# First full kernel for one vision-tower layer: patch embedding, selective-scan mixer, and top-2 mixture of experts with routed tiles

A Trainium2 kernel in raw Bass, reviewed for correctness before it was run.

## The reference

~~~python
import numpy as np
import jax
import jax.numpy as jnp
def _softmax(x, axis=-1):
    return jax.nn.softmax(x, axis=axis)
def _gelu(x):
    return jax.nn.gelu(x, approximate=True)
def _silu(x):
    return jax.nn.silu(x)
def _sigmoid(x):
    return jax.nn.sigmoid(x)
def _layernorm(x, axis=-1, eps=1e-05):
    m = jnp.mean(x, axis=axis, keepdims=True)
    v = jnp.var(x, axis=axis, keepdims=True)
    return (x - m) / jnp.sqrt(v + eps)
def _scatter_add(tgt, idx, src, axis=0):
    return tgt.at[idx].add(src)
def _segment_sum(src, seg, n):
    return jax.ops.segment_sum(src, seg, n)
kernel_name = 'mk_vit_tower_d1_tok_img768_r4_e5d518'
def setup_inputs(seed: int=0):
    np.random.seed(seed)
    _w = jnp.asarray
    def _rec_inputs():
        import jax
        import jax.numpy as jnp
        _rk = jax.random.key(seed)
        x = -0.000125008 + 0.999885 * jax.random.normal(jax.random.fold_in(_rk, 1), (16, 2, 128, 128), jnp.float32)
        return x
    x = _rec_inputs()
    def _L0_tok_setup():
        import jax, jax.numpy as jnp
        import numpy as np
        PATCH = 16
        def _patchify(x, p):
            B, C, H, W = x.shape
            nh, nw = (H // p, W // p)
            patch_dim = C * p * p
            x = x.reshape(B, C, nh, p, nw, p)
            x = jnp.transpose(x, (0, 1, 2, 4, 3, 5))
            return x.reshape(B, -1, patch_dim)
        key = jax.random.key(seed)
        k1, k2, k3, k4 = jax.random.split(key, 4)
        B, C, H, W = (64, 2, 128, 128)
        dim = 192
        num_patches = H // PATCH * (W // PATCH)
        patch_dim = C * PATCH * PATCH
        x = jax.random.normal(k1, (B, C, H, W), dtype=jnp.float32)
        proj_w = jax.random.normal(k2, (dim, patch_dim), dtype=jnp.float32) * 0.02
        proj_b = jax.random.normal(k3, (dim,), dtype=jnp.float32) * 0.02
        pos_emb = jax.random.normal(k4, (1, num_patches, dim), dtype=jnp.float32) * 0.02
        return {'x': x, 'proj_w': proj_w, 'proj_b': proj_b, 'pos_emb': pos_emb}
    _L0_tok_all = _L0_tok_setup()
    _L0_tok_in = {k: v for k, v in _L0_tok_all.items() if k in ('proj_w', 'proj_b', 'pos_emb')}
    del _L0_tok_all
    def _L0_attn_setup():
        import jax, jax.numpy as jnp
        import numpy as np
        def silu(x):
            return x * jax.nn.sigmoid(x)
        key = jax.random.key(seed)
        ks = jax.random.split(key, 12)
        B, S, Dm = (2, 512, 192)
        I, N, R, K = (384, 16, 48, 4)
        s = 0.02
        return {'input_states': jax.random.normal(ks[0], (B, S, Dm), jnp.float32), 'in_proj_w': jax.random.normal(ks[1], (2 * I, Dm), jnp.float32) * s, 'conv_w': jax.random.normal(ks[2], (I, 1, K), jnp.float32) * s, 'conv_b': jax.random.normal(ks[3], (I,), jnp.float32) * s, 'x_proj_w': jax.random.normal(ks[4], (R + 2 * N, I), jnp.float32) * s, 'dt_proj_w': jax.random.normal(ks[5], (I, R), jnp.float32) * s, 'dt_proj_b': jax.random.normal(ks[6], (I,), jnp.float32) * s, 'A_log': jax.random.normal(ks[7], (I, N), jnp.float32) * 0.5, 'D': jax.random.normal(ks[8], (I,), jnp.float32) * s, 'out_proj_w': jax.random.normal(ks[9], (Dm, I), jnp.float32) * s, 'alpha': jax.random.uniform(ks[10], (I,), jnp.float32), 'feature_gating': jax.random.uniform(ks[11], (I,), jnp.float32)}
    _L0_attn_all = _L0_attn_setup()
    _L0_attn_in = {k: v for k, v in _L0_attn_all.items() if k in ('in_proj_w', 'conv_w', 'conv_b', 'x_proj_w', 'dt_proj_w', 'dt_proj_b', 'A_log', 'D', 'out_proj_w', 'alpha', 'feature_gating')}
    del _L0_attn_all
    def _L0_ffn_setup():
        import jax, jax.numpy as jnp
        import numpy as np
        DIM = 192
        HID = 512
        E = 8
        TOP_K = 2
        def _ffn(t, a, b, c):
            return jax.nn.silu(t @ a.T) * (t @ c.T) @ b.T
        key = jax.random.key(seed)
        ks = jax.random.split(key, 9)
        s = 0.02
        return {'x': jax.random.normal(ks[0], (2, 256, DIM), dtype=jnp.float32), 'gate_w': jax.random.normal(ks[1], (E, DIM), dtype=jnp.float32) * s, 'w1': jax.random.normal(ks[2], (E, HID, DIM), dtype=jnp.float32) * s, 'w2': jax.random.normal(ks[3], (E, DIM, HID), dtype=jnp.float32) * s, 'w3': jax.random.normal(ks[4], (E, HID, DIM), dtype=jnp.float32) * s, 'ws1': jax.random.normal(ks[5], (HID, DIM), dtype=jnp.float32) * s, 'ws2': jax.random.normal(ks[6], (DIM, HID), dtype=jnp.float32) * s, 'ws3': jax.random.normal(ks[7], (HID, DIM), dtype=jnp.float32) * s}
    _L0_ffn_all = _L0_ffn_setup()
    _L0_ffn_in = {k: v for k, v in _L0_ffn_all.items() if k in ('gate_w', 'w1', 'w2', 'w3', 'ws1', 'ws2', 'ws3')}
    del _L0_ffn_all
    return {'x': x, 'L0_tok_proj_w': _L0_tok_in['proj_w'], 'L0_tok_proj_b': _L0_tok_in['proj_b'], 'L0_tok_pos_emb': _L0_tok_in['pos_emb'], 'L0_attn_in_proj_w': _L0_attn_in['in_proj_w'], 'L0_attn_conv_w': _L0_attn_in['conv_w'], 'L0_attn_conv_b': _L0_attn_in['conv_b'], 'L0_attn_x_proj_w': _L0_attn_in['x_proj_w'], 'L0_attn_dt_proj_w': _L0_attn_in['dt_proj_w'], 'L0_attn_dt_proj_b': _L0_attn_in['dt_proj_b'], 'L0_attn_A_log': _L0_attn_in['A_log'], 'L0_attn_D': _L0_attn_in['D'], 'L0_attn_out_proj_w': _L0_attn_in['out_proj_w'], 'L0_attn_alpha': _L0_attn_in['alpha'], 'L0_attn_feature_gating': _L0_attn_in['feature_gating'], 'L0_ffn_gate_w': _L0_ffn_in['gate_w'], 'L0_ffn_w1': _L0_ffn_in['w1'], 'L0_ffn_w2': _L0_ffn_in['w2'], 'L0_ffn_w3': _L0_ffn_in['w3'], 'L0_ffn_ws1': _L0_ffn_in['ws1'], 'L0_ffn_ws2': _L0_ffn_in['ws2'], 'L0_ffn_ws3': _L0_ffn_in['ws3']}
def reference(x, L0_tok_proj_w, L0_tok_proj_b, L0_tok_pos_emb, L0_attn_in_proj_w, L0_attn_conv_w, L0_attn_conv_b, L0_attn_x_proj_w, L0_attn_dt_proj_w, L0_attn_dt_proj_b, L0_attn_A_log, L0_attn_D, L0_attn_out_proj_w, L0_attn_alpha, L0_attn_feature_gating, L0_ffn_gate_w, L0_ffn_w1, L0_ffn_w2, L0_ffn_w3, L0_ffn_ws1, L0_ffn_ws2, L0_ffn_ws3):
    import jax
    import jax.numpy as jnp
    def _L0_tok_ref(x, proj_w, proj_b, pos_emb):
        import jax, jax.numpy as jnp
        import numpy as np
        PATCH = 16
        def _patchify(x, p):
            B, C, H, W = x.shape
            nh, nw = (H // p, W // p)
            patch_dim = C * p * p
            x = x.reshape(B, C, nh, p, nw, p)
            x = jnp.transpose(x, (0, 1, 2, 4, 3, 5))
            return x.reshape(B, -1, patch_dim)
        patches = _patchify(x, PATCH)
        out = jnp.einsum('bnp,dp->bnd', patches, proj_w) + proj_b
        return out + pos_emb
    def _L0_attn_ref(input_states, in_proj_w, conv_w, conv_b, x_proj_w, dt_proj_w, dt_proj_b, A_log, D, out_proj_w, alpha, feature_gating):
        import jax, jax.numpy as jnp
        import numpy as np
        def silu(x):
            return x * jax.nn.sigmoid(x)
        Bsz, S, _ = input_states.shape
        I, N = A_log.shape
        R = dt_proj_w.shape[1]
        K = conv_w.shape[-1]
        proj = jnp.einsum('bsd,ed->bse', input_states, in_proj_w)
        hidden, gate = jnp.split(proj.transpose(0, 2, 1), 2, axis=1)
        h = jax.lax.conv_general_dilated(hidden, conv_w, window_strides=(1,), padding=[(K - 1, 0)], dimension_numbers=('NCH', 'OIH', 'NCH'), feature_group_count=I)
        h = silu(h + conv_b[None, :, None])
        ssm_p = jnp.einsum('bis,ei->bse', h, x_proj_w)
        ts, Bm, Cm = jnp.split(ssm_p, [R, R + N], axis=-1)
        dt = jax.nn.softplus(jnp.einsum('bsr,ir->bsi', ts, dt_proj_w) + dt_proj_b)
        dt = dt.transpose(0, 2, 1)
        dt = dt.at[:, :, -1].multiply(alpha[None, :])
        A = -jnp.exp(A_log.astype(jnp.float32))
        dA = jnp.exp(A[None, :, None, :] * dt[:, :, :, None])
        dBu = dt[:, :, :, None] * Bm[:, None, :, :] * h[:, :, :, None]
        def step(state, xs):
            dA_t, dBu_t, C_t = xs
            state = dA_t * state + dBu_t
            y = jnp.einsum('bin,bn->bi', state, C_t)
            return (state, y)
        init = jnp.zeros((Bsz, I, N), input_states.dtype)
        _, ys = jax.lax.scan(step, init, (dA.transpose(2, 0, 1, 3), dBu.transpose(2, 0, 1, 3), Cm.transpose(1, 0, 2)))
        y = ys.transpose(1, 2, 0)
        y = (y + h * D[None, :, None]) * silu(gate)
        y = y.at[:, :, -1].multiply(feature_gating[None, :])
        return jnp.einsum('bis,di->bsd', y, out_proj_w)
    def _L0_ffn_ref(x, gate_w, w1, w2, w3, ws1, ws2, ws3):
        import jax, jax.numpy as jnp
        import numpy as np
        DIM = 192
        HID = 512
        E = 8
        TOP_K = 2
        def _ffn(t, a, b, c):
            return jax.nn.silu(t @ a.T) * (t @ c.T) @ b.T
        B, S, D = x.shape
        xf = x.reshape(-1, D)
        T = xf.shape[0]
        logits = xf @ gate_w.T
        scores = jax.nn.softmax(logits, axis=-1)
        topk_w, topk_idx = jax.lax.top_k(scores, TOP_K)
        topk_w = topk_w / (topk_w.sum(-1, keepdims=True) + 1e-20)
        cw = jnp.zeros((T, E), xf.dtype).at[jnp.arange(T)[:, None], topk_idx].add(topk_w)
        y = jnp.zeros_like(xf)
        for e in range(E):
            y = y + cw[:, e:e + 1] * _ffn(xf, w1[e], w2[e], w3[e])
        y = y + _ffn(xf, ws1, ws2, ws3)
        return y.reshape(B, S, D)
    h = _L0_tok_ref(x, L0_tok_proj_w, L0_tok_proj_b, L0_tok_pos_emb)
    h = h + _L0_attn_ref(_layernorm(h, axis=-1), L0_attn_in_proj_w, L0_attn_conv_w, L0_attn_conv_b, L0_attn_x_proj_w, L0_attn_dt_proj_w, L0_attn_dt_proj_b, L0_attn_A_log, L0_attn_D, L0_attn_out_proj_w, L0_attn_alpha, L0_attn_feature_gating)
    h = h + _L0_ffn_ref(_layernorm(h, axis=-1), L0_ffn_gate_w, L0_ffn_w1, L0_ffn_w2, L0_ffn_w3, L0_ffn_ws1, L0_ffn_ws2, L0_ffn_ws3)
    return h
_drawn_inputs = setup_inputs
def setup_inputs(seed=0):
    import zlib
    import numpy as np
    out = dict(_drawn_inputs(seed))
    spreads = {}
    factors = {'L0_attn_in_proj_w': 8.0,
     'L0_attn_conv_w': 8.0,
     'L0_attn_conv_b': 8.0,
     'L0_attn_x_proj_w': 8.0,
     'L0_attn_dt_proj_w': 8.0,
     'L0_attn_dt_proj_b': 8.0,
     'L0_attn_A_log': 8.0,
     'L0_attn_D': 64.0,
     'L0_attn_out_proj_w': 8.0,
     'L0_attn_alpha': 8.0,
     'L0_attn_feature_gating': 8.0,
     'L0_ffn_gate_w': 8.0,
     'L0_ffn_w1': 8.0,
     'L0_ffn_w2': 8.0,
     'L0_ffn_w3': 8.0,
     'L0_ffn_ws1': 8.0,
     'L0_ffn_ws2': 8.0,
     'L0_ffn_ws3': 8.0}
    for name, (base, spread) in spreads.items():
        noise = np.random.default_rng([zlib.crc32(name.encode()), seed]).standard_normal(out[name].shape)
        drawn = base * np.exp(spread * noise) if base else spread * noise
        out[name] = jnp.asarray(drawn.astype(out[name].dtype))
    for name, factor in factors.items():
        out[name] = (out[name] * factor).astype(out[name].dtype)
    return out
~~~

## The kernel

A first version; none has passed the check yet.

The kernel runs the whole layer on one core with hand-placed semaphores. The host lays out patches and weights. The device then does patch projection, layer norm, in-projection, causal convolution, and a scan over four quads of states with double-buffered decay and input rings. For the expert stage it ranks tokens by expert with matmul prefix sums, scatters them into 128-row tiles, and runs a software-pipelined loop over 8 shared and 24 routed tiles. Results are gathered and combined with the top-2 weights. Experts 2 to 7 are loaded late into the memory that the scan rings used, so that everything fits in SBUF.

~~~python
import numpy as np
import concourse.bass as bass
import concourse.mybir as mybir
from concourse.alu_op_type import AluOpType as ALU
from contextlib import ExitStack
F32 = mybir.dt.float32
I32 = mybir.dt.int32
U32 = mybir.dt.uint32
ACT = mybir.ActivationFunctionType
AX = mybir.AxisListType
B, C_IN, IMG, PATCH = 16, 2, 128, 16
S = (IMG // PATCH) ** 2
D = 192
DA, DB = 128, D - 128
PD = C_IN * PATCH * PATCH
PK = PD // 128
T = B * S
TT = T // 128
G = 2
GT = T // G
GB = B // G
TPG = TT // G
I = 384
IC = I // 128
N = 16
R = 48
K = 4
NQ = 4
Q = N // NQ
E = 8
HID = 512
HC = HID // 128
SLOT_TILES = 2 * T // 128 + E
TILES = TT + SLOT_TILES
EPS = 1e-5
PARAMS = K + 1 + 1 + N + 1 + 1 + 1
P_CW, P_CB, P_DTB, P_A, P_D, P_ALPHA, P_FG = 0, K, K + 1, K + 2, K + 2 + N, K + 3 + N, K + 4 + N
def program(nc, xT_d, projT_d, projb_d, pos_d, inT_d, par_d, xpT_d, dtT_d, outT_d, gateT_d, w13T_d, w2T_d, out_d):
    ctx = ExitStack()
    with ctx:
        def sb(name, shape, dt=F32):
            return ctx.enter_context(nc.sbuf_tensor(name, shape, dt))
        def sem(name):
            return ctx.enter_context(nc.semaphore(name))
        bc_d = nc.dram_tensor("bc_scratch", [2, G * N, GT], F32).ap()
        rows_d = nc.dram_tensor("rows_scratch", [TILES * 128, D], F32).ap()
        y_d = nc.dram_tensor("y_scratch", [TILES * 128, D], F32).ap()
        projT = sb("projT", [128, PK, D])
        inTa = sb("inTa", [DA, 2 * I])
        inTb = sb("inTb", [DB, 2 * I])
        par = sb("par", [128, IC, PARAMS])
        negA = sb("negA", [128, IC, N])
        diagD = sb("diagD", [128, IC, 128])
        xpT = sb("xpT", [128, IC, R + 2 * N])
        dtT = sb("dtT", [R, I])
        outT = sb("outT", [128, IC, D])
        gateTa = sb("gateTa", [DA, E])
        gateTb = sb("gateTb", [DB, E])
        EW = 4 * HID + HC * D
        experts = sb("experts", [128, E + 1, EW])
        w13a = experts[0:DA, :, 0:2 * HID]
        w13b = experts[0:DB, :, 2 * HID:4 * HID]
        w2 = experts[:, :, 4 * HID:EW]
        LATE = range(2, E)
        late = experts[:, 2:E, :].rearrange("p e n -> p (e n)")
        ident = sb("ident", [128, 128])
        ones = sb("ones", [128, 128])
        before = sb("before", [128, 128])
        iota_i = sb("iota_i", [128, SLOT_TILES], I32)
        iota = sb("iota", [128, SLOT_TILES])
        steps = sb("steps", [128, TT])
        neghalf = sb("neghalf", [128, TPG])
        zeros = sb("zeros", [128, 4 * D])
        posb = sb("posb", [128, D])
        projb = sb("projb", [128, D])
        h0 = sb("h0", [128, TT, D])
        xn = sb("xn", [128, TT, D])
        stats = sb("stats", [128, TT, 6])
        mv = sb("mv", [128, TT, 2])
        veps = sb("veps", [128, TT])
        rstd = sb("rstd", [128, TT])
        xnTa = sb("xnTa", [DA, T])
        xnTb = sb("xnTb", [DB, T])
        ssm = sb("ssm", [R + 2 * N, GT])
        h = sb("h", [128, G, IC, GT])
        dt = sb("dt", [128, G, IC, GT])
        u = sb("u", [128, G, IC, GT])
        sg = sb("sg", [128, G, IC, GT])
        lg = sb("lg", [128, TT, E])
        sc = sb("sc", [128, TT, E])
        red = sb("red", [128, 4, TT])
        m8 = sb("m8", [128, TT, 8])
        ix = sb("ix", [128, TT, 8], U32)
        ixf = sb("ixf", [128, 2, TT])
        wk = sb("wk", [128, 2, TT])
        hot = sb("hot", [128, 2, TT, E])
        msum = sb("msum", [128, TT, E])
        mcum = sb("mcum", [128, TT + 1, E])
        rank = sb("rank", [128, TT, E])
        cnt = sb("cnt", [128, E])
        gt = sb("gt", [128, E * TT])
        ntile = sb("ntile", [128, E])
        tend = sb("tend", [128, E])
        base = sb("base", [128, E])
        posf = sb("posf", [128, 2, TT])
        pos_i = sb("pos_i", [128, 2, TT], I32)
        tcmp = sb("tcmp", [128, SLOT_TILES, E])
        tef = sb("tef", [128, TILES])
        te = sb("te", [128, TILES], I32)
        xs = sb("xs", [128, 2, D])
        xsTa = sb("xsTa", [DA, 2, 128])
        xsTb = sb("xsTb", [DB, 2, 128])
        RING = 4 * NQ * GT
        assert 2 * RING <= len(LATE) * EW
        ring = late[:, 0:RING].rearrange("p (r n) -> p r n", r=4)
        bc = late[:, RING:2 * RING].rearrange("p (r b q t) -> p r b q t", r=2, b=2, q=NQ)
        xT = bc[:, :, :, :, :].rearrange("p a b q t -> p (a b q t)")[:, 0:PK * T].rearrange("p (k t) -> p k t", k=PK)
        hp = ring[:, :, :].rearrange("p r n -> p (r n)")[:, 0:G * IC * GB * (S + K - 1)].rearrange(
            "p (g i b s) -> p g i b s", g=G, i=IC, b=GB)
        hflat = h[:, :, :, :].rearrange("p g i t -> p (g i t)")
        sa = hflat[:, 0:2 * HID].rearrange("p (r n) -> p r n", r=2)
        hm = hflat[:, 2 * HID:4 * HID].rearrange("p (r n) -> p r n", r=2)
        hT = hflat[:, 4 * HID:6 * HID].rearrange("p (r c n) -> p r c n", r=2, c=HC)
        uflat = u[:, :, :, :].rearrange("p g i t -> p (g i t)")
        ysb = uflat[:, 0:2 * D].rearrange("p (r n) -> p r n", r=2)
        yg = [dt[:, :, :, :].rearrange("p g i t -> p (g i t)")[:, 0:TT * D].rearrange("p (t d) -> p t d", t=TT),
              uflat[:, 2 * D:(TT + 2) * D].rearrange("p (t d) -> p t d", t=TT),
              sg[:, :, :, :].rearrange("p g i t -> p (g i t)")[:, 0:TT * D].rearrange("p (t d) -> p t d", t=TT)]
        ps = ctx.enter_context(nc.psum_tensor("ps", [128, 8, 512], F32))
        def decay(r):
            return ring[:, r, :].rearrange("p (n b s) -> p n b s", n=NQ, b=GB)
        def state(r):
            return ring[:, 2 + r, :]
        ld_x = [sem(f"ld_x{g}") for g in range(G)]
        ld_proj = sem("ld_proj")
        ld_par = sem("ld_par")
        ld_mid = sem("ld_mid")
        ld_w = sem("ld_w")
        ident_ok = sem("ident_ok")
        pool_c = sem("pool_c")
        dve_c = sem("dve_c")
        act_c = sem("act_c")
        consts_ok = sem("consts_ok")
        patch_mm = sem("patch_mm")
        h0_ok = sem("h0_ok")
        aggr_ok = sem("aggr_ok")
        rstd_ok = sem("rstd_ok")
        xn_ok = sem("xn_ok")
        xn_tr = sem("xn_tr")
        xnT_ok = sem("xnT_ok")
        in_mm = sem("in_mm")
        in_used = sem("in_used")
        pads_ok = sem("pads_ok")
        hidden_ok = sem("hidden_ok")
        conv_ok = sem("conv_ok")
        h_ok = sem("h_ok")
        xp_mm = sem("xp_mm")
        ssm_ok = sem("ssm_ok")
        bc_st = sem("bc_st")
        bc_ld = [sem(f"bc_ld{r}") for r in range(2)]
        dt_mm = sem("dt_mm")
        dt_lin = sem("dt_lin")
        lnp_ok = sem("lnp_ok")
        expA_ok = sem("expA_ok")
        negA_ok = sem("negA_ok")
        diag_ok = sem("diag_ok")
        dt_ok = sem("dt_ok")
        u_ok = sem("u_ok")
        decay_zero = sem("decay_zero")
        decay_ok = sem("decay_ok")
        dbu_ok = sem("dbu_ok")
        scan_ok = sem("scan_ok")
        cs_ok = sem("cs_ok")
        ysum_mm = sem("ysum_mm")
        yevac = sem("yevac")
        y_ok = sem("y_ok")
        op_mm = sem("op_mm")
        h1_ok = sem("h1_ok")
        rows_st = sem("rows_st")
        zero_ok = sem("zero_ok")
        zero_st = sem("zero_st")
        lg_mm = sem("lg_mm")
        lmax_ok = sem("lmax_ok")
        lexp_ok = sem("lexp_ok")
        mcum_ok = sem("mcum_ok")
        rank_mm = sem("rank_mm")
        pos_ok = sem("pos_ok")
        te_ok = sem("te_ok")
        scat_st = sem("scat_st")
        xs_ld = [sem(f"xs_ld{r}") for r in range(2)]
        xs_tr = sem("xs_tr")
        xsT_ok = sem("xsT_ok")
        up_a = sem("up_a")
        up_c = sem("up_c")
        sa_ok = sem("sa_ok")
        hm_ok = sem("hm_ok")
        hm_tr = sem("hm_tr")
        hT_ok = sem("hT_ok")
        down_mm = sem("down_mm")
        ysb_ok = sem("ysb_ok")
        y_st = [sem(f"y_st{r}") for r in range(2)]
        sh_ld = sem("sh_ld")
        gat_ld = sem("gat_ld")
        fin_ok = sem("fin_ok")
        out_st = sem("out_st")
        STEPS = Q * IC
        rows_v = rows_d.rearrange("(s p) d -> s p d", p=128)
        y_v = y_d.rearrange("(s p) d -> s p d", p=128)
        out_v = out_d.rearrange("(s p) d -> s p d", p=128)
        def wait(eng, signal, count):
            if not isinstance(count, int) or count > 0:
                eng.wait_ge(signal, count)
        block = ctx.enter_context(nc.Block())
        def stage_loop(eng, parts, routed_ready=None):
            def step(s, r, ends):
                for lag, part in parts:
                    if not ends or 0 <= s + lag < TILES:
                        part(s + lag, (r + lag) % 2)
            for s in range(-2, 2):
                step(s, s % 2, True)
            with eng.Fori(0, (TT - 4) // 2) as j:
                for r in range(2):
                    step(j * 2 + (r + 2), r, False)
            if routed_ready:
                routed_ready()
            with eng.Fori(0, (TILES - TT) // 2) as j:
                for r in range(2):
                    step(j * 2 + (r + TT - 2), r, False)
            for s in range(TILES - 2, TILES + 1):
                step(s, s % 2, True)
        @block.sync
        def _(sp):
            xT_v = xT_d.rearrange("(k p) t -> p k t", p=128)
            sp.dma_start(xT[:, :, 0:GT], xT_v[:, :, 0:GT]).then_inc(ld_x[0], 16)
            sp.dma_start(xT[:, :, GT:T], xT_v[:, :, GT:T]).then_inc(ld_x[1], 16)
            def load_expert(e):
                sp.dma_start(w13a[:, e, :], w13T_d[e, 0:DA, :]).then_inc(ld_w, 16)
                sp.dma_start(w13b[:, e, :], w13T_d[e, DA:D, :]).then_inc(ld_w, 16)
                sp.dma_start(w2[:, e, :].rearrange("p (c d) -> p c d", c=HC),
                             w2T_d[e].rearrange("(c p) d -> p c d", p=128)).then_inc(ld_w, 16)
            for e in (E, *range(LATE[0])):
                load_expert(e)
            for g in range(G):
                sp.wait_ge(ssm_ok, g + 1)
                for b in range(2):
                    sp.dma_start(bc_d[b, g * N:(g + 1) * N, :],
                                 ssm[R + b * N:R + (b + 1) * N, :]).then_inc(bc_st, 16)
            sp.wait_ge(patch_mm, TT)
            sp.wait_ge(bc_st, 32 * G)
            def load_quad(z, r):
                for b in range(2):
                    sp.dma_start(bc[:, r, b, :, :],
                                 bc_d[b].rearrange("(z q) t -> z q t", q=NQ)[z].partition_broadcast(128)
                                 ).then_inc(bc_ld[r], 16)
            for r in range(2):
                load_quad(r, r)
            with sp.Fori(0, G * Q // 2 - 1) as zz:
                for r in range(2):
                    sp.wait_ge(cs_ok, zz * (2 * IC) + IC * (r + 1))
                    load_quad(zz * 2 + (r + 2), r)
            sp.wait_ge(ysum_mm, G * STEPS)
            for e in LATE:
                load_expert(e)
            for t in range(TT):
                sp.wait_ge(xn_ok, TT + t + 1)
                sp.dma_start(rows_v[t], xn[:, t, :]).then_inc(rows_st, 16)
            sp.wait_ge(rows_st, 16 * TT)
            def load_rows(n, r):
                wait(sp, xs_tr, n - 1)
                sp.dma_start(xs[:, r, :], rows_v[n]).then_inc(xs_ld[r], 16)
            def store_result(n, r):
                sp.wait_ge(ysb_ok, n + 1)
                sp.dma_start(y_v[n], ysb[:, r, :]).then_inc(y_st[r], 16)
            for n in range(TT):
                load_rows(n, n % 2)
                if n >= 5:
                    store_result(n - 5, (n - 5) % 2)
            sp.wait_ge(scat_st, 16 * 2 * TT)
            with sp.Fori(0, SLOT_TILES // 2) as j:
                for r in range(2):
                    load_rows(j * 2 + (r + TT), r)
                    store_result(j * 2 + (r + TT - 5), 1 - r)
            for n in range(TILES - 5, TILES):
                store_result(n, n % 2)
            for r in range(2):
                sp.wait_ge(y_st[r], 16 * TT // 2)
            sp.dma_start(yg[2], y_v[0:TT].rearrange("s p d -> p s d")).then_inc(sh_ld, 16)
            sp.wait_ge(sh_ld, 16)
        def inverse_deviation(pool, chain, n):
            pool.wait_ge(aggr_ok, n + 1)
            sl = slice(TPG * (n % G), TPG * (n % G) + TPG)
            chain(pool.tensor_scalar(veps[:, sl], mv[:, sl, 1], EPS, 1.0, ALU.add, ALU.mult))
            pool.tensor_tensor(rstd[:, sl], veps[:, sl], neghalf[:, :], ALU.pow).then_inc(rstd_ok, 1)
        def scan_inputs(pool, g):
            with pool.Fori(0, Q // 2) as jj:
                for r in range(2):
                    pool.wait_ge(bc_ld[r], 32 * (Q // 2) * g + 32 + jj * 32)
                    for i in range(IC):
                        n = r * IC + i
                        pool.wait_ge(ysum_mm, max(STEPS * g + n - 1, 0) + jj * (2 * IC))
                        pool.tensor_tensor(
                            state(n % 2).rearrange("p (n t) -> p n t", n=NQ),
                            u[:, g, i, :].unsqueeze(1).to_broadcast([128, NQ, GT]),
                            bc[:, r, 0, :, :], ALU.mult).then_inc(dbu_ok, 1)
        @block.gpsimd
        def _(pool):
            link = [0]
            def chain(ins):
                link[0] += 1
                ins.then_inc(pool_c, 1)
                pool.wait_ge(pool_c, link[0])
            chain(pool.memset(ident[:, :], 0.0))
            pool.affine_select(out=ident[:, :], in_=ident[:, :], compare_op=ALU.not_equal, fill=1.0, base=0,
                               pattern=[[-1, 128]], channel_multiplier=1).then_inc(ident_ok, 1)
            pool.memset(neghalf[:, :], -0.5).then_inc(ident_ok, 1)
            chain(pool.memset(before[:, :], 1.0))
            pool.affine_select(out=before[:, :], in_=before[:, :], compare_op=ALU.is_gt, fill=0.0, base=0,
                               pattern=[[1, 128]], channel_multiplier=-1).then_inc(consts_ok, 1)
            pool.memset(ones[:, :], 1.0).then_inc(consts_ok, 1)
            pool.iota(iota_i[:, :], pattern=[[1, SLOT_TILES]], base=0, channel_multiplier=0).then_inc(consts_ok, 1)
            pool.memset(zeros[:, :], 0.0).then_inc(zero_ok, 1)
            pool.wait_ge(ident_ok, 2)
            for g in range(G):
                inverse_deviation(pool, chain, g)
            for g in range(G):
                pool.wait_ge(dt_ok, g + 1)
                pool.tensor_tensor(u[:, g, :, :], dt[:, g, :, :], h[:, g, :, :], ALU.mult).then_inc(u_ok, 1)
            pool.wait_ge(u_ok, G)
            for g in range(G):
                scan_inputs(pool, g)
                inverse_deviation(pool, chain, G + g)
            pool.wait_ge(pos_ok, 1)
            pool.wait_ge(zero_st, 16 * (SLOT_TILES // 4))
            for t in range(TT):
                for k in range(2):
                    pool.indirect_dma_start(
                        out=rows_d, out_offset=bass.IndirectOffsetOnAxis(ap=pos_i[:, k, t:t + 1], axis=0),
                        in_=xn[:, t, :], in_offset=None).then_inc(scat_st, 16)
            for r in range(2):
                pool.wait_ge(y_st[r], 16 * (TILES // 2))
            for t in range(TT):
                for k in range(2):
                    pool.indirect_dma_start(
                        out=yg[k][:, t, :], out_offset=None, in_=y_d,
                        in_offset=bass.IndirectOffsetOnAxis(ap=pos_i[:, k, t:t + 1], axis=0)).then_inc(gat_ld, 16)
        def transposed_to_sbuf(act, n):
            g = n % G
            act.wait_ge(xn_tr, n + 1)
            act.activation(xnTa[:, g * GT:(g + 1) * GT], ps[:, 2, :], ACT.Copy).then_inc(xnT_ok, 1)
            act.activation(xnTb[:, g * GT:(g + 1) * GT], ps[0:DB, 3, :], ACT.Copy).then_inc(xnT_ok, 1)
        @block.scalar
        def _(act):
            link = [0]
            def chain(ins):
                link[0] += 1
                ins.then_inc(act_c, 1)
                act.wait_ge(act_c, link[0])
            act.dma_start(projT[:, :, :], projT_d.rearrange("(k p) d -> p k d", p=128)).then_inc(ld_proj, 16)
            act.dma_start(projb[:, :], projb_d.partition_broadcast(128)).then_inc(ld_proj, 16)
            for half in range(2):
                act.dma_start(posb[half * S:(half + 1) * S, :], pos_d).then_inc(ld_proj, 16)
            act.dma_start(inTa[:, :], inT_d[0:DA, :]).then_inc(ld_par, 16)
            act.dma_start(inTb[:, :], inT_d[DA:D, :]).then_inc(ld_par, 16)
            act.dma_start(par[:, :, :], par_d.rearrange("(i p) n -> p i n", p=128)).then_inc(ld_par, 16)
            act.dma_start(xpT[:, :, :], xpT_d.rearrange("(i p) n -> p i n", p=128)).then_inc(ld_mid, 16)
            act.dma_start(dtT[:, :], dtT_d).then_inc(ld_mid, 16)
            act.dma_start(outT[:, :, :], outT_d.rearrange("(i p) n -> p i n", p=128)).then_inc(ld_mid, 16)
            act.dma_start(gateTa[:, :], gateT_d[0:DA, :]).then_inc(ld_mid, 16)
            act.dma_start(gateTb[:, :], gateT_d[DA:D, :]).then_inc(ld_mid, 16)
            act.wait_ge(zero_ok, 1)
            for z in range(SLOT_TILES // 4):
                act.dma_start(rows_v[TT + 4 * z:TT + 4 * z + 4].rearrange("s p d -> p s d"),
                              zeros[:, :].rearrange("p (s d) -> p s d", s=4)).then_inc(zero_st, 16)
            for g in range(G):
                transposed_to_sbuf(act, g)
                if g == 0:
                    act.wait_ge(pads_ok, 1)
                for m in range(2 * IC):
                    n = 2 * IC * g + m
                    act.wait_ge(in_mm, n + 1)
                    if m < IC:
                        act.activation(hp[:, g, m, :, K - 1:],
                                       ps[:, 4 + n % 4, :].rearrange("p (b s) -> p b s", b=GB),
                                       ACT.Copy).then_inc(hidden_ok, 1)
                    else:
                        act.activation(sg[:, g, m - IC, :], ps[:, 4 + n % 4, :], ACT.Silu).then_inc(hidden_ok, 1)
            for g in range(G):
                act.wait_ge(conv_ok, g + 1)
                act.activation(h[:, g, :, :], u[:, g, :, :], ACT.Silu).then_inc(h_ok, 1)
            act.wait_ge(ld_par, 48)
            act.activation(negA[:, :, :], par[:, :, P_A:P_A + N], ACT.Exp).then_inc(expA_ok, 1)
            act.wait_ge(h_ok, G)
            for g in range(G):
                for i in range(IC):
                    act.wait_ge(dt_mm, IC * g + i + 1)
                    act.activation(dt[:, g, i, :], ps[:, 1 + i, :], ACT.Identity,
                                   bias=par[:, i, P_DTB:P_DTB + 1]).then_inc(dt_lin, 1)
                act.wait_ge(dt_lin, IC * (g + 1))
                chain(act.activation(u[:, g, :, :], dt[:, g, :, :], ACT.Abs))
                chain(act.activation(u[:, g, :, :], u[:, g, :, :], ACT.Exp, scale=-1.0))
                act.activation(u[:, g, :, :], u[:, g, :, :], ACT.Ln, bias=1.0).then_inc(lnp_ok, 1)
            act.wait_ge(negA_ok, 1)
            act.wait_ge(decay_zero, 1)
            for g in range(G):
                act.wait_ge(dt_ok, g + 1)
                with act.Fori(0, Q // 2) as jj:
                    for n in range(2 * IC):
                        r, i = n // IC, n % IC
                        act.wait_ge(scan_ok, max(STEPS * g + n - 1, 0) + jj * (2 * IC))
                        for q in range(NQ):
                            last = act.activation(
                                decay(n % 2)[:, q, :, 1:],
                                dt[:, g, i, :].rearrange("p (b s) -> p b s", b=GB)[:, :, 1:], ACT.Exp,
                                scale=negA[:, i, :].rearrange("p (j r q) -> p j r q", r=2, q=NQ)[:, jj, r, q:q + 1])
                        last.then_inc(decay_ok, 1)
            for g in range(G):
                transposed_to_sbuf(act, G + g)
            act.wait_ge(lmax_ok, 1)
            act.activation(sc[:, :, :], lg[:, :, :], ACT.Exp).then_inc(lexp_ok, 1)
            def x_copy(s, r):
                act.wait_ge(xs_tr, s + 1)
                act.activation(xsTa[:, r, :], ps[:, 4, 0:128], ACT.Copy)
                act.activation(xsTb[:, r, :], ps[0:DB, 4, 128:256], ACT.Copy).then_inc(xsT_ok, 1)
            def silu(s, r):
                act.wait_ge(up_a, s + 1)
                wait(act, hm_ok, s - 1)
                act.activation(sa[:, r, :], ps[:, r, :], ACT.Silu).then_inc(sa_ok, 1)
            def h_copy(s, r):
                act.wait_ge(hm_tr, s + 1)
                act.activation(hT[:, r, :, :], ps[:, 5, :].rearrange("p (c n) -> p c n", c=HC),
                               ACT.Copy).then_inc(hT_ok, 1)
            stage_loop(act, [(2, x_copy), (1, silu), (0, h_copy)])
            for t in range(TT):
                act.wait_ge(fin_ok, t + 1)
                act.dma_start(out_v[t], h0[:, t, :]).then_inc(out_st, 16)
            act.wait_ge(out_st, 16 * TT)
        @block.vector
        def _(dve):
            link = [0]
            def chain(ins):
                link[0] += 1
                ins.then_inc(dve_c, 1)
                dve.wait_ge(dve_c, link[0])
            def layer_norm(n):
                tiles = range(TPG * (n % G), TPG * (n % G) + TPG)
                for t in tiles:
                    last = dve.bn_stats(stats[:, t, :], h0[:, t, :])
                chain(last)
                for t in tiles:
                    last = dve.bn_aggr(mv[:, t, :], stats[:, t, :])
                last.then_inc(aggr_ok, 1)
            def normed(n):
                dve.wait_ge(rstd_ok, n + 1)
                for t in range(TPG * (n % G), TPG * (n % G) + TPG):
                    dve.tensor_scalar(xn[:, t, :], h0[:, t, :], mv[:, t, 0:1], rstd[:, t:t + 1],
                                      ALU.subtract, ALU.mult).then_inc(xn_ok, 1)
            dve.memset(hp[:, :, :, :, 0:K - 1].rearrange("p g i b s -> p (g i b) s"), 0.0).then_inc(pads_ok, 1)
            dve.wait_ge(ld_proj, 64)
            chain(dve.tensor_tensor(posb[:, :], posb[:, :], projb[:, :], ALU.add))
            for g in range(G):
                for t in range(TPG * g, TPG * (g + 1)):
                    dve.wait_ge(patch_mm, t + 1)
                    dve.tensor_tensor(h0[:, t, :], ps[:, t % 2, 0:D], posb[:, :], ALU.add).then_inc(h0_ok, 1)
                dve.wait_ge(h0_ok, TPG * (g + 1))
                layer_norm(g)
            for g in range(G):
                normed(g)
            dve.wait_ge(consts_ok, 3)
            chain(dve.tensor_copy(iota[:, :], iota_i[:, :]))
            dve.tensor_scalar(steps[:, :], iota[:, 0:TT], 128.0, None, ALU.mult)
            dve.wait_ge(ld_par, 48)
            for g in range(G):
                for i in range(IC):
                    dve.wait_ge(hidden_ok, 2 * IC * g + i + 1)
                    out = u[:, g, i, :].rearrange("p (b s) -> p b s", b=GB)
                    chain(dve.tensor_scalar(out, hp[:, g, i, :, 0:S], par[:, i, P_CW:P_CW + 1],
                                            par[:, i, P_CB:P_CB + 1], ALU.mult, ALU.add))
                    for k in range(1, K):
                        ins = dve.scalar_tensor_tensor(out, hp[:, g, i, :, k:k + S], par[:, i, P_CW + k:P_CW + k + 1],
                                                       out, ALU.mult, ALU.add)
                        if i == IC - 1 and k == K - 1:
                            ins.then_inc(conv_ok, 1)
                        else:
                            chain(ins)
            dve.wait_ge(conv_ok, G)
            for r in range(2):
                dve.memset(decay(r)[:, :, :, 0:1].rearrange("p n b s -> p (n b) s"), 0.0).then_inc(decay_zero, 1)
            dve.wait_ge(expA_ok, 1)
            dve.tensor_scalar(negA[:, :, :], negA[:, :, :], -1.0, None, ALU.mult).then_inc(negA_ok, 1)
            dve.wait_ge(ident_ok, 2)
            for i in range(IC):
                dve.tensor_scalar(diagD[:, i, :], ident[:, :], par[:, i, P_D:P_D + 1], None, ALU.mult).then_inc(diag_ok, 1)
            for g in range(G):
                dve.wait_ge(xp_mm, g + 1)
                if g:
                    dve.wait_ge(bc_st, 32 * g)
                    dve.wait_ge(dt_mm, IC * g)
                dve.tensor_copy(ssm[:, :], ps[0:R + 2 * N, 0, :]).then_inc(ssm_ok, 1)
                dve.wait_ge(lnp_ok, g + 1)
                chain(dve.scalar_tensor_tensor(dt[:, g, :, :], dt[:, g, :, :], 0.0, u[:, g, :, :], ALU.max, ALU.add))
                for i in range(IC):
                    end = dt[:, g, i, S - 1::S]
                    last = dve.tensor_scalar(end, end, par[:, i, P_ALPHA:P_ALPHA + 1], None, ALU.mult)
                last.then_inc(dt_ok, 1)
            dve.wait_ge(decay_zero, 2)
            for g in range(G):
                with dve.Fori(0, Q // 2) as jj:
                    for n in range(2 * IC):
                        r, i = n // IC, n % IC
                        s = STEPS * g + n
                        dve.wait_ge(decay_ok, s + 1 + jj * (2 * IC))
                        dve.wait_ge(dbu_ok, s + 1 + jj * (2 * IC))
                        dve.tensor_tensor_scan(state(n % 2), ring[:, n % 2, :], state(n % 2), 0.0,
                                               ALU.mult, ALU.add).then_inc(scan_ok, 1)
                        dve.wait_ge(scan_ok, s + 1 + jj * (2 * IC))
                        dve.tensor_tensor(state(n % 2), state(n % 2),
                                          bc[:, r, 1, :, :].rearrange("p n t -> p (n t)"),
                                          ALU.mult).then_inc(cs_ok, 1)
                dve.wait_ge(ysum_mm, STEPS * (g + 1))
                dve.wait_ge(hidden_ok, 2 * IC * (g + 1))
                for i in range(IC):
                    dve.tensor_tensor(sg[:, g, i, :], ps[:, 4 + i, :], sg[:, g, i, :], ALU.mult).then_inc(yevac, 1)
                dve.wait_ge(yevac, IC * (g + 1))
                for i in range(IC):
                    end = sg[:, g, i, S - 1::S]
                    dve.tensor_scalar(end, end, par[:, i, P_FG:P_FG + 1], None, ALU.mult).then_inc(y_ok, 1)
                for t in range(TPG * g, TPG * (g + 1)):
                    dve.wait_ge(op_mm, t + 1)
                    dve.tensor_tensor(h0[:, t, :], ps[:, t % 2, 0:D], h0[:, t, :], ALU.add).then_inc(h1_ok, 1)
                dve.wait_ge(h1_ok, TPG * (g + 1))
                layer_norm(G + g)
                dve.wait_ge(xn_tr, G)
                normed(G + g)
            def over_e(ap):
                return ap.unsqueeze(2).to_broadcast([128, TT, E])
            dve.wait_ge(lg_mm, 1)
            chain(dve.tensor_copy(lg[:, :, :], ps[:, 7, 0:TT * E].rearrange("p (t e) -> p t e", t=TT)))
            chain(dve.tensor_reduce(red[:, 0, :], lg[:, :, :], AX.X, ALU.max))
            dve.tensor_tensor(lg[:, :, :], lg[:, :, :], over_e(red[:, 0, :]), ALU.subtract).then_inc(lmax_ok, 1)
            dve.wait_ge(lexp_ok, 1)
            chain(dve.tensor_reduce(red[:, 1, :], sc[:, :, :], AX.X, ALU.add))
            chain(dve.reciprocal(red[:, 1, :], red[:, 1, :]))
            chain(dve.tensor_tensor(sc[:, :, :], sc[:, :, :], over_e(red[:, 1, :]), ALU.mult))
            for t in range(TT):
                last = dve.max(m8[:, t, :], sc[:, t, :])
            chain(last)
            for t in range(TT):
                last = dve.max_index(ix[:, t, :], m8[:, t, :], sc[:, t, :])
            chain(last)
            for k in range(2):
                last = dve.tensor_copy(ixf[:, k, :], ix[:, :, k])
            chain(last)
            for k in range(2):
                last = dve.tensor_tensor(hot[:, k, :, :], iota[:, 0:E].unsqueeze(1).to_broadcast([128, TT, E]),
                                         over_e(ixf[:, k, :]), ALU.is_equal)
            chain(last)
            dve.memset(mcum[:, 0, :], 0.0)
            chain(dve.tensor_tensor(msum[:, :, :], hot[:, 0, :, :], hot[:, 1, :, :], ALU.add))
            for t in range(TT):
                ins = dve.tensor_tensor(mcum[:, t + 1, :], mcum[:, t, :], msum[:, t, :], ALU.add)
                if t < TT - 1:
                    chain(ins)
                else:
                    ins.then_inc(mcum_ok, 1)
            chain(dve.tensor_tensor(red[:, 2, :], m8[:, :, 0], m8[:, :, 1], ALU.add))
            chain(dve.tensor_scalar(red[:, 2, :], red[:, 2, :], 1e-20, None, ALU.add))
            chain(dve.reciprocal(red[:, 2, :], red[:, 2, :]))
            for k in range(2):
                last = dve.tensor_tensor(wk[:, k, :], m8[:, :, k], red[:, 2, :], ALU.mult)
            chain(last)
            dve.wait_ge(rank_mm, 1)
            dve.tensor_copy(rank[:, :, :], ps[:, 7, 128:128 + TT * E].rearrange("p (t e) -> p t e", t=TT))
            chain(dve.tensor_copy(cnt[:, :], ps[:, 7, 128 + TT * E:128 + (TT + 1) * E]))
            gt_v = gt[:, :].rearrange("p (e k) -> p e k", k=TT)
            chain(dve.tensor_tensor(gt_v, cnt[:, :].unsqueeze(2).to_broadcast([128, E, TT]),
                                    steps[:, :].unsqueeze(1).to_broadcast([128, E, TT]), ALU.is_gt))
            chain(dve.tensor_reduce(ntile[:, :], gt_v, AX.X, ALU.add))
            chain(dve.tensor_tensor_scan(tend[:, :], ones[:, 0:E], ntile[:, :], 0.0, ALU.mult, ALU.add))
            chain(dve.tensor_tensor(base[:, :], tend[:, :], ntile[:, :], ALU.subtract))
            chain(dve.tensor_scalar(base[:, :], base[:, :], float(TT), 128.0, ALU.add, ALU.mult))
            chain(dve.tensor_tensor(rank[:, :, :], rank[:, :, :],
                                    base[:, :].unsqueeze(1).to_broadcast([128, TT, E]), ALU.add))
            for k in range(2):
                last = dve.tensor_tensor(hot[:, k, :, :], hot[:, k, :, :], rank[:, :, :], ALU.mult)
            chain(last)
            chain(dve.tensor_reduce(posf[:, :, :], hot[:, :, :, :], AX.X, ALU.add))
            dve.tensor_copy(pos_i[:, :, :], posf[:, :, :]).then_inc(pos_ok, 1)
            chain(dve.tensor_tensor(tcmp[:, :, :], iota[:, :].unsqueeze(2).to_broadcast([128, SLOT_TILES, E]),
                                    tend[:, :].unsqueeze(1).to_broadcast([128, SLOT_TILES, E]), ALU.is_ge))
            dve.memset(tef[:, 0:TT], float(E))
            chain(dve.tensor_reduce(tef[:, TT:], tcmp[:, :, :], AX.X, ALU.add))
            chain(dve.tensor_scalar(tef[:, TT:], tef[:, TT:], float(E - 1), None, ALU.min))
            dve.tensor_copy(te[:, :], tef[:, :]).then_inc(te_ok, 1)
            def gated(s, r):
                dve.wait_ge(up_c, s + 1)
                dve.wait_ge(sa_ok, s + 1)
                dve.tensor_tensor(hm[:, r, :], ps[:, 2 + r, :], sa[:, r, :], ALU.mult).then_inc(hm_ok, 1)
            def result(s, r):
                dve.wait_ge(down_mm, s + 1)
                if isinstance(s, int):
                    wait(dve, y_st[r], 16 * (s // 2))
                else:
                    dve.wait_ge(y_st[r], s * 8 - 8 * r)
                dve.tensor_copy(ysb[:, r, :], ps[:, 6 + r, 0:D]).then_inc(ysb_ok, 1)
            stage_loop(dve, [(1, gated), (-1, result)])
            dve.wait_ge(sh_ld, 16)
            chain(dve.tensor_tensor(h0[:, :, :], h0[:, :, :], yg[2], ALU.add))
            dve.wait_ge(gat_ld, 16 * 2 * TT)
            for t in range(TT):
                last = dve.scalar_tensor_tensor(h0[:, t, :], yg[0][:, t, :], wk[:, 0, t:t + 1], h0[:, t, :],
                                                ALU.mult, ALU.add)
            chain(last)
            for t in range(TT):
                dve.scalar_tensor_tensor(h0[:, t, :], yg[1][:, t, :], wk[:, 1, t:t + 1], h0[:, t, :],
                                         ALU.mult, ALU.add).then_inc(fin_ok, 1)
        @block.tensor
        def _(pe):
            def transposes(n):
                g = n % G
                pe.wait_ge(xn_ok, TPG * (n + 1))
                if n:
                    pe.wait_ge(xnT_ok, 2 * n)
                for q in range(TPG):
                    t = TPG * g + q
                    pe.transpose(ps[:, 2, 128 * q:128 * (q + 1)], xn[:, t, 0:DA], ident[:, :])
                    last = pe.transpose(ps[0:DB, 3, 128 * q:128 * (q + 1)], xn[:, t, DA:D], ident[:, :])
                last.then_inc(xn_tr, 1)
            pe.wait_ge(ld_proj, 64)
            for t in range(TT):
                if t % TPG == 0:
                    pe.wait_ge(ld_x[t // TPG], 16)
                if t >= 2:
                    pe.wait_ge(h0_ok, t - 1)
                for k in range(PK):
                    last = pe.matmul(ps[:, t % 2, 0:D], xT[:, k, 128 * t:128 * (t + 1)], projT[:, k, :],
                                     start=(k == 0), stop=(k == PK - 1))
                last.then_inc(patch_mm, 1)
            pe.wait_ge(ident_ok, 2)
            for g in range(G):
                transposes(g)
                pe.wait_ge(xnT_ok, 2 * (g + 1))
                if g == 0:
                    pe.wait_ge(ld_par, 48)
                for m in range(2 * IC):
                    n = 2 * IC * g + m
                    if n >= 4:
                        pe.wait_ge(hidden_ok, n - 3)
                    pe.matmul(ps[:, 4 + n % 4, :], inTa[:, 128 * m:128 * (m + 1)], xnTa[:, GT * g:GT * (g + 1)],
                              start=True, stop=False)
                    pe.matmul(ps[:, 4 + n % 4, :], inTb[:, 128 * m:128 * (m + 1)], xnTb[:, GT * g:GT * (g + 1)],
                              start=False, stop=True).then_inc(in_mm, 1)
            pe.wait_ge(ld_mid, 80)
            pe.wait_ge(h0_ok, TT)
            pe.wait_ge(xnT_ok, 2 * G)
            for g in range(G):
                pe.wait_ge(h_ok, g + 1)
                if g:
                    pe.wait_ge(ssm_ok, g)
                for i in range(IC):
                    last = pe.matmul(ps[0:R + 2 * N, 0, :], xpT[:, i, :], h[:, g, i, :], start=(i == 0), stop=(i == IC - 1))
                last.then_inc(xp_mm, 1)
                pe.wait_ge(ssm_ok, g + 1)
                if g:
                    pe.wait_ge(dt_lin, IC * g)
                for i in range(IC):
                    pe.matmul(ps[:, 1 + i, :], dtT[:, 128 * i:128 * (i + 1)], ssm[0:R, :],
                              start=True, stop=True).then_inc(dt_mm, 1)
            pe.wait_ge(diag_ok, IC)
            for g in range(G):
                if g == 0:
                    pe.wait_ge(hidden_ok, 2 * IC * G)
                else:
                    pe.wait_ge(yevac, IC * g)
                for i in range(IC):
                    pe.matmul(ps[:, 4 + i, :], diagD[:, i, :], h[:, g, i, :], start=True, stop=True)
                with pe.Fori(0, Q // 2) as jj:
                    for n in range(2 * IC):
                        pe.wait_ge(cs_ok, STEPS * g + n + 1 + jj * (2 * IC))
                        for q in range(NQ):
                            last = pe.matmul(ps[:, 4 + n % IC, :], ident[:, :], state(n % 2)[:, q * GT:(q + 1) * GT],
                                             start=False, stop=True, skip_group_check=True)
                        last.then_inc(ysum_mm, 1)
                pe.wait_ge(y_ok, IC * (g + 1))
                if g == 0:
                    pe.wait_ge(dt_lin, IC * G)
                for t in range(TPG * g, TPG * (g + 1)):
                    q = t % TPG
                    if t >= 2:
                        pe.wait_ge(h1_ok, t - 1)
                    for i in range(IC):
                        last = pe.matmul(ps[:, t % 2, 0:D], sg[:, g, i, 128 * q:128 * (q + 1)], outT[:, i, :],
                                         start=(i == 0), stop=(i == IC - 1))
                    last.then_inc(op_mm, 1)
                transposes(G + g)
            pe.wait_ge(xnT_ok, 4 * G)
            for t in range(TT):
                o = ps[:, 7, t * E:(t + 1) * E]
                pe.matmul(o, xnTa[:, 128 * t:128 * (t + 1)], gateTa[:, :], start=True, stop=False)
                last = pe.matmul(o, xnTb[:, 128 * t:128 * (t + 1)], gateTb[:, :], start=False, stop=True)
            last.then_inc(lg_mm, 1)
            pe.wait_ge(mcum_ok, 1)
            pe.wait_ge(consts_ok, 3)
            o = ps[:, 7, 128:128 + (TT + 1) * E]
            pe.matmul(o, ones[:, :], mcum[:, :, :].rearrange("p t e -> p (t e)"), start=True, stop=True)
            pe.matmul(o[:, 0:TT * E], before[:, :], msum[:, :, :].rearrange("p t e -> p (t e)"),
                      start=False, stop=True, skip_group_check=True).then_inc(rank_mm, 1)
            def x_transposes(s, r):
                if isinstance(s, int):
                    pe.wait_ge(xs_ld[r], 16 * (s // 2 + 1))
                else:
                    pe.wait_ge(xs_ld[r], s * 8 - 8 * r + 16)
                wait(pe, xsT_ok, s)
                pe.transpose(ps[:, 4, 0:128], xs[:, r, 0:DA], ident[:, :])
                pe.transpose(ps[0:DB, 4, 128:256], xs[:, r, DA:D], ident[:, :]).then_inc(xs_tr, 1)
            routed = [False]
            def expert(s):
                if not routed[0]:
                    return E
                return pe.value_load(te[0:1, s:s + 1] if isinstance(s, int) else te[0:1, bass.ds(s, 1)],
                                     min_val=0, max_val=E)
            def up(s, r):
                e = expert(s)
                pe.wait_ge(xsT_ok, s + 1)
                wait(pe, hm_ok, s - 1)
                for c, done in ((0, up_a), (1, up_c)):
                    o = ps[:, 2 * c + r, :]
                    pe.matmul(o, xsTa[:, r, :], w13a[:, e, c * HID:(c + 1) * HID], start=True, stop=False)
                    pe.matmul(o, xsTb[:, r, :], w13b[:, e, c * HID:(c + 1) * HID], start=False, stop=True).then_inc(done, 1)
            def h_transposes(s, r):
                pe.wait_ge(hm_ok, s + 1)
                wait(pe, hT_ok, s)
                for c in range(HC):
                    last = pe.transpose(ps[:, 5, 128 * c:128 * (c + 1)], hm[:, r, 128 * c:128 * (c + 1)], ident[:, :])
                last.then_inc(hm_tr, 1)
            def down(s, r):
                e = expert(s)
                pe.wait_ge(hT_ok, s + 1)
                wait(pe, ysb_ok, s - 1)
                for c in range(HC):
                    last = pe.matmul(ps[:, 6 + r, 0:D], hT[:, r, c, :], w2[:, e, c * D:(c + 1) * D],
                                     start=(c == 0), stop=(c == HC - 1))
                last.then_inc(down_mm, 1)
            def routed_ready():
                pe.wait_ge(te_ok, 1)
                pe.wait_ge(ld_w, 16 * 3 * (E + 1))
                routed[0] = True
            pe.wait_ge(ld_w, 16 * 3 * (LATE[0] + 1))
            stage_loop(pe, [(2, x_transposes), (1, up), (0, h_transposes), (-1, down)], routed_ready)
_ARRAYS = ("xT", "projT", "projb", "pos", "inT", "params", "xpT", "dtT", "outT", "gateT", "w13T", "w2T")
def kernel(x, L0_tok_proj_w, L0_tok_proj_b, L0_tok_pos_emb, L0_attn_in_proj_w, L0_attn_conv_w, L0_attn_conv_b,
           L0_attn_x_proj_w, L0_attn_dt_proj_w, L0_attn_dt_proj_b, L0_attn_A_log, L0_attn_D, L0_attn_out_proj_w,
           L0_attn_alpha, L0_attn_feature_gating, L0_ffn_gate_w, L0_ffn_w1, L0_ffn_w2, L0_ffn_w3,
           L0_ffn_ws1, L0_ffn_ws2, L0_ffn_ws3):
    import concourse.bacc as bacc
    from concourse.bass_utils import run_bass_kernel_spmd
    a = np.asarray
    col = lambda v: a(v).reshape(I, 1)
    side = IMG // PATCH
    w1 = np.concatenate([a(L0_ffn_w1), a(L0_ffn_ws1)[None]]).transpose(0, 2, 1)
    w3 = np.concatenate([a(L0_ffn_w3), a(L0_ffn_ws3)[None]]).transpose(0, 2, 1)
    laid = {
        "xT": a(x).reshape(B, C_IN, side, PATCH, side, PATCH).transpose(1, 3, 5, 0, 2, 4).reshape(PD, T),
        "projT": a(L0_tok_proj_w).T,
        "projb": a(L0_tok_proj_b),
        "pos": a(L0_tok_pos_emb)[0],
        "inT": a(L0_attn_in_proj_w).T,
        "params": np.concatenate([a(L0_attn_conv_w)[:, 0], col(L0_attn_conv_b), col(L0_attn_dt_proj_b),
                                  a(L0_attn_A_log), col(L0_attn_D), col(L0_attn_alpha),
                                  col(L0_attn_feature_gating)], axis=1),
        "xpT": a(L0_attn_x_proj_w).T,
        "dtT": a(L0_attn_dt_proj_w).T,
        "outT": a(L0_attn_out_proj_w).T,
        "gateT": a(L0_ffn_gate_w).T,
        "w13T": np.concatenate([w1, w3], axis=2),
        "w2T": np.concatenate([a(L0_ffn_w2), a(L0_ffn_ws2)[None]]).transpose(0, 2, 1),
    }
    laid = {n: np.ascontiguousarray(v) for n, v in laid.items()}
    nc = bacc.Bacc("TRN2", target_bir_lowering=False, num_devices=1)
    args = [nc.dram_tensor("in_" + n, laid[n].shape, F32, kind="ExternalInput").ap() for n in _ARRAYS]
    out = nc.dram_tensor("out", (T, D), F32, kind="ExternalOutput").ap()
    program(nc, *args, out)
    r = run_bass_kernel_spmd(nc, [{"in_" + n: v for n, v in laid.items()}], core_ids=[0])
    return r.results[0]["out"].reshape(B, S, D)
~~~

## The check

The check is the build for the chip, then a run in the instruction-level simulator with its race detector on. The run must end, and the outputs must be finite and agree with the reference within bounds. The ways it can end:

A. it passes
B. a data race: two accesses to the same memory (SBUF, PSUM or DRAM) that nothing orders, a PSUM bank conflict among them
C. a semaphore race: a wait that different increments can meet, or an increment or clear that is not ordered with a wait and can change what the wait sees
D. deadlock or hang: instructions wait on each other for ever, whether the build finds the cycle, the simulator stops, or the run times out
E. NaN or inf turns up in an output or on the way
F. wrong values: finite, but they differ from the reference by more than the check allows
G. a read of memory that was never written or still holds another tile's data, or an access out of bounds
H. the build refuses the kernel: no space, an operand or instruction that the hardware rules do not allow, or a check of the builder such as low-precision accumulation
I. the chip stops the program with an error

## The review, before the run

**Space.** The SBUF tensors sum to about 203,300 bytes per partition, under the roughly 208 KiB usable. `2 * RING` is 16384 against 16896 floats in `late`. PSUM is exactly eight banks.

**Aliases, found ordered.**
- `xT` lives in `bc`. Quads load only after `sp.wait_ge(patch_mm, TT)`.
- `hp` lives in ring slots 0 and 1. The decay memsets follow `dve.wait_ge(conv_ok, G)`, and ACT's decay writes follow `dt_ok`.
- Late experts overwrite the rings after `sp.wait_ge(ysum_mm, G * STEPS)`, which is 24 and is the last reader.
- `sa`, `hm`, `hT` fill `h` exactly (3072 floats). `ysb` and `yg[1]` are disjoint in `u`.

**Scan counts.** There are 12 steps per group, and step s uses slot s%2. Pool waits `ysum_mm` >= s-1 and ACT waits `scan_ok` >= s-1. The `max(..., 0)` form makes step 6 wait for 6 instead of 5, which is stricter but already reachable. `bc_ld[r]` takes 32 per quad, with thresholds 32, 64, 96, 128. Column 0 of each decay row stays zero, so the state resets per image.

**PSUM.** Banks 0/1 alternate under `h0_ok` and `h1_ok`. Banks 2/3 are held by `xnT_ok` and `dt_lin`, and banks 4 to 6 by `hidden_ok` and `yevac`. `down` reaches bank 7 only after `hm_ok`, which DVE raises after copying `rank` and `cnt`.

**Expert pipeline.** The trips cover s = -2..1, 2..5, 6..29, 30..32. For tile s, `hm[:, r]` is reused after `up_c` >= s+1, which PE issues after the transposes of s-2. `hT` is covered likewise by `hm_tr`. SP's load n and store n-5 need only PE step n-4, so there is no cycle. Store totals are 16 per slot, matching 256.

**Routing.** `ntile` sums to at most 23 of 24 slots. `before` is strictly upper, so ranks are exclusive. Empty slots are zero-filled before the scatter.

**Doubtful: `ld_w`.** PE waits `ld_w` for `16 * 3 * (LATE[0] + 1)` = 144, meaning the nine early expert loads. SP issues 18 more loads on the same semaphore after `ysum_mm`, and nobody has waited for 144 first. Eight early completions plus one late completion also make 144. The Trainium skill's DMA page says completions on one queue are not FIFO and asks for one semaphore per in-flight slot. In time the early loads finish long before. A detector that goes by ordering could report this.

**Doubtful: builder rules.** A dynamic index on the `scale=negA...[:, jj, r, q:q+1]` pointer and `ALU.pow` on Pool are unproven here. The scatters into `rows_d` run beside SP's reads of tiles 0 to 7. The rows are disjoint, provided the detector resolves indices.

**Least trusted: the host layout of `xT`.** The reference transposes to (B, C, nh, nw, p, p) and then does `x.reshape(B, -1, patch_dim)` with `patch_dim` = 512. Channel stays outside the patch grid. Token n therefore holds channel n//32, patches 2(n%32) and 2(n%32)+1, 256 pixels each.

The kernel uses `.transpose(1, 3, 5, 0, 2, 4).reshape(PD, T)`. Its feature index is (channel, row, column) and its token index is (image, nh, nw). Token n holds patch n of channel 0, then patch n of channel 1.

For token 0, features 256..511 are channel 0 patch 1 in the reference and channel 1 patch 0 here. Token 32 is entirely channel 1 in the reference, while here it is patch 32 of both channels. Per image only two half-rows of features agree: token 0's first and token 63's second.

The inputs are unit normals, so the projected tokens are essentially unrelated to the reference's. The values stay finite, the shapes match, and nothing downstream restores the order. The position embedding, scan order and routing all act on the wrong tokens. This alone excludes a pass.

**Numerics.** Softplus is the stable form, large decay exponents underflow to zero, and variance is biased as in the reference. No NaN source was found.

Chances: A 1, B 8, C 30, D 4, E 2, F 44, G 2, H 8, I 1.

Forecast: F.

## The result

The version gave wrong values.

~~~text
output 0 (16, 64, 192): relative error 1.301e+00 (under 2e-2 is asked for); farthest at (8, 63, 7): -540.4829711914062 for 2167.58984375
~~~

## The repair

A later version passed the same check. Against the failing version:

~~~diff
--- before.py
+++ after.py
@@ -759,7 +759,8 @@
     w1 = np.concatenate([a(L0_ffn_w1), a(L0_ffn_ws1)[None]]).transpose(0, 2, 1)
     w3 = np.concatenate([a(L0_ffn_w3), a(L0_ffn_ws3)[None]]).transpose(0, 2, 1)
     laid = {
-        "xT": a(x).reshape(B, C_IN, side, PATCH, side, PATCH).transpose(1, 3, 5, 0, 2, 4).reshape(PD, T),
+        "xT": (a(x).reshape(B, C_IN, side, PATCH, side, PATCH).transpose(0, 1, 2, 4, 3, 5)
+               .reshape(T, PD).T),
         "projT": a(L0_tok_proj_w).T,
         "projb": a(L0_tok_proj_b),
         "pos": a(L0_tok_pos_emb)[0],
~~~

## Why

The fault is on the host, in the array built before the device program runs: `"xT": a(x).reshape(B, C_IN, side, PATCH, side, PATCH).transpose(1, 3, 5, 0, 2, 4).reshape(PD, T)`.

**What the reference does.** `_patchify` transposes with `(0, 1, 2, 4, 3, 5)`, which gives (image, channel, nh, nw, row, column). It then calls `x.reshape(B, -1, patch_dim)` with `patch_dim` = 2 · 16 · 16 = 512. Channel stays outside the patch grid, so one row of 512 values is two neighbouring patches of a single channel. Each channel holds 8 · 8 · 256 = 16384 values, or 32 rows. Token n therefore holds channel n//32, patches 2(n%32) and 2(n%32)+1.

**What the kernel does.** The order `(1, 3, 5, 0, 2, 4)` puts (channel, row, column) in the feature index and (image, nh, nw) in the token index. Token n holds patch n of channel 0 followed by patch n of channel 1.

Both layouts give 64 tokens of 512 features per image, so no shape disagrees. In an image only two half-rows coincide: the first half of token 0 and the second half of token 63. Every token has at least one wrong half. For token 63 the reference's first half is channel 1 patch 62, and the kernel supplies channel 0 patch 63.

**How it reaches the output.** The device uses the array as given. SP loads it with `xT_d.rearrange("(k p) t -> p k t", p=128)`. PE contracts `xT[:, k, 128 * t:128 * (t + 1)]` with `projT[:, k, :]`. The position embedding, scan, routing and final `reshape(B, S, D)` all follow the column order. The run ends with finite numbers of the right shape, computed from tokens that the reference does not form: each mixes two channels, while a reference token holds one. The tool reports a relative error of 1.301e+00 where 2e-2 is asked for. An error above 1 is what largely unrelated token contents would give, and it is far from rounding.

**The repair.** It replaces the expression by `.transpose(0, 1, 2, 4, 3, 5)` followed by `.reshape(T, PD).T`. These are the reference's own axis order and flattening, over the whole batch at once, then turned so that features are rows. The array keeps its shape (512, 1024), and the existing `np.ascontiguousarray` line makes the turned view contiguous. This cures the fault, because the kernel now projects the same 512 values per token as the reference.

The diff contains nothing else. Every semaphore, bank and alias of the failing version is in the passing one, so none of them caused the result.

**Not settled.** The error measure's exact formula is not printed. No run compares the projected tokens alone, so the share of the error that later stages add is unknown. The farthest element lies in token 63, the last of its image. That token is the one scaled by `P_ALPHA` and `P_FG`, which may explain its large magnitude, but no run isolates this.

## On a chip

The fault would do the same harm on a chip: the wrong arrangement is made in numpy on the host, and the device would compute wrong values from it with no error. This rests on the kernel's code and the reference; no chip run is shown.

## The review in hindsight

The review named the cause and chose the right letter. The deciding step was to follow the reference past its transpose to `x.reshape(B, -1, patch_dim)` and to work out single tokens: "Token n therefore holds channel n//32, patches 2(n%32) and 2(n%32)+1". Setting that against `(1, 3, 5, 0, 2, 4)` gave a definite contradiction at token 0, and the count of two agreeing half-rows per image is correct.

Its other doubts did not materialise. The shared `ld_w` semaphore, given 30 for C, is unchanged in the version that passed, so the check does not object to it; that does not show that the wait is safe on a chip. The same holds for `ALU.pow` on Pool, the dynamic `scale` pointer, and the scatters that run beside reads of `rows_d`. The review marked all of these as doubtful and did not state them as faults.

## What to carry to other kernels

When a kernel prepares its inputs on the host, derive each layout from the reference's transpose and reshape together, and write out which source elements one or two rows receive. A name such as patchify does not fix the order: here the channel axis stayed outside the patch grid, and with two channels the usual patch layout has the same shape but other contents. Matching shapes and token counts say nothing about order. A finite result with a relative error above 1 is too far off for rounding and is a reason to check input arrangement as well as synchronisation.
